# A change to a kernel

A Trainium2 kernel in Tile. Each change is traced through the code before it is run; then its result is given, and at the end why.

## The inputs

From the reference program:

~~~python
kernel_name = 'mk_adj_preln_d2_adj_512_cae5a0'
def setup_inputs(seed: int = 0):
    np.random.seed(seed)
    _w = jnp.asarray
    def _rec_inputs():
        import jax
        import jax.numpy as jnp
        _gk = jax.random.key(seed)
        x = -0.0002928 + 1 * jax.random.normal(jax.random.fold_in(_gk, 1), (4096, 512), jnp.float32)
        _w = (1.0 + jnp.arange(4096, dtype=jnp.float32)) ** -0.5
        _w = _w / _w.mean()
        _pij = jnp.clip(0.000976562 * _w[:, None] * _w[None, :], 0.0, 1.0)
        _a = jax.random.uniform(jax.random.fold_in(_gk, 2), (4096, 4096)) < _pij
        _af = _a.astype(jnp.float32)
        adj = _af
        return x, adj
    x, adj = _rec_inputs()
    def _L0_gnn_setup():
        import jax, jax.numpy as jnp
        import numpy as np
        N = 8192
        D_IN = 512
        D_OUT = 512
        NEG_BIG = -9000000000000000.0
        key = jax.random.key(seed)
        kx, ka, kw, kb, kn, ke = jax.random.split(key, 6)
        x = jax.random.normal(kx, (N, D_IN), dtype=jnp.float32)
        adj = (jax.random.uniform(ka, (N, N)) > 0.9).astype(jnp.float32)
        stdv = 1.0 / np.sqrt(D_OUT)
        weight = jax.random.uniform(kw, (D_IN, D_OUT), minval=-stdv, maxval=stdv, dtype=jnp.float32)
        bias = jax.random.uniform(kb, (D_OUT,), minval=-stdv, maxval=stdv, dtype=jnp.float32)
        node_w = jax.random.uniform(kn, (D_IN, 1), minval=-1.0, maxval=1.0, dtype=jnp.float32)
        stdv_e = 1.0 / np.sqrt(D_IN)
        edge_w = jax.random.uniform(ke, (D_IN, D_IN), minval=-stdv_e, maxval=stdv_e, dtype=jnp.float32)
        return {'x': x, 'adj': adj, 'weight': weight, 'bias': bias, 'node_w': node_w, 'edge_w': edge_w}
    _L0_gnn_all = _L0_gnn_setup()
    _L0_gnn_in = {k: v for k, v in _L0_gnn_all.items() if k in ('weight', 'bias', 'node_w', 'edge_w', )}
    del _L0_gnn_all
    def _L1_gnn_setup():
        import jax, jax.numpy as jnp
        import numpy as np
        N, IN_DIM, H, D = (4096, 512, 8, 64)
        NEG = -1000000000.0
        key = jax.random.key(seed)
        k1, k2, k3, k4, k5, k6 = jax.random.split(key, 6)
        data = jax.random.normal(k1, (N, IN_DIM), dtype=jnp.float32)
        r = jax.random.uniform(k2, (N, N), dtype=jnp.float32)
        connectivity = jnp.where(r < 0.05, 0.0, NEG).astype(jnp.float32)
        lim_w = float(np.sqrt(6.0 / (IN_DIM + H * D)))
        W = jax.random.uniform(k3, (H * D, IN_DIM), jnp.float32, -lim_w, lim_w)
        b = jnp.zeros((H * D,), jnp.float32)
        lim_p = float(np.sqrt(6.0 / (H * D + 1)))
        src_proj = jax.random.uniform(k4, (1, H, D), jnp.float32, -lim_p, lim_p)
        trg_proj = jax.random.uniform(k5, (1, H, D), jnp.float32, -lim_p, lim_p)
        return {'data': data, 'connectivity': connectivity, 'W': W, 'b': b, 'src_proj': src_proj, 'trg_proj': trg_proj}
    _L1_gnn_all = _L1_gnn_setup()
    _L1_gnn_in = {k: v for k, v in _L1_gnn_all.items() if k in ('W', 'b', 'src_proj', 'trg_proj', )}
    del _L1_gnn_all
    return {
        "x": x,
        "adj": adj,
        "L0_gnn_weight": _L0_gnn_in["weight"],
        "L0_gnn_bias": _L0_gnn_in["bias"],
        "L0_gnn_node_w": _L0_gnn_in["node_w"],
        "L0_gnn_edge_w": _L0_gnn_in["edge_w"],
        "L1_gnn_W": _L1_gnn_in["W"],
        "L1_gnn_b": _L1_gnn_in["b"],
        "L1_gnn_src_proj": _L1_gnn_in["src_proj"],
        "L1_gnn_trg_proj": _L1_gnn_in["trg_proj"],
    }
~~~

## The kernel

This version passes the check below.

~~~python
from contextlib import ExitStack
import concourse.bass as bass
import concourse.tile as tile
from concourse import bass_isa, mybir
from concourse._compat import with_exitstack
from concourse.masks import make_identity
FP = mybir.dt.float32
AF = mybir.ActivationFunctionType
ALU = mybir.AluOpType
AX = mybir.AxisListType
PSUM = bass.MemoryType.PSUM
DRAM = bass.MemoryType.DRAM
P = 128
NEG_BIG = -9000000000000000.0
EPS = 1e-5
SLOPE = 0.01
def row_bcast(ap, n, offset=0):
    return bass.AP(tensor=ap.tensor, offset=ap.offset + offset, ap=[[0, P], [1, n]])
@with_exitstack
def kernel_body(
    ctx: ExitStack,
    tc: tile.TileContext,
    x: bass.AP,
    adj: bass.AP,
    adj_t: bass.AP,
    weight: bass.AP,
    bias: bass.AP,
    node_w: bass.AP,
    edge_w: bass.AP,
    w1t: bass.AP,
    b1: bass.AP,
    src_proj: bass.AP,
    trg_proj: bass.AP,
    out: bass.AP,
):
    nc = tc.nc
    N, F = x.shape
    H, D = 8, 64
    HG = 4
    NT = N // P
    KC = F // P
    BL = 512
    NB = N // BL
    TB = BL // P
    const = ctx.enter_context(tc.tile_pool(name="const", bufs=1))
    dram = ctx.enter_context(tc.tile_pool(name="dram", bufs=1, space=DRAM))
    ident = const.tile([P, P], FP, name="ident")
    make_identity(nc, ident)
    eps = const.tile([P, 1], FP, name="eps")
    nc.vector.memset(eps, EPS)
    x1 = dram.tile([N, F], FP, name="x1")
    z_d = dram.tile([H * NT, P], FP, name="z_d")
    def relu_layernorm(h, xt, pool):
        st = pool.tile([P, 6], FP, name="st")
        nc.vector.bn_stats(st, xt)
        mv = pool.tile([P, 2], FP, name="mv")
        nc.vector.bn_aggr(mv, st)
        sd = pool.tile([P, 1], FP, name="sd")
        nc.scalar.activation(sd, mv[:, 1:2], AF.Sqrt, bias=eps)
        rs = pool.tile([P, 1], FP, name="rs")
        nc.vector.reciprocal(rs, sd)
        mr = pool.tile([P, 1], FP, name="mr")
        nc.vector.scalar_tensor_tensor(mr, mv[:, 0:1], -1.0, rs, op0=ALU.mult, op1=ALU.mult)
        nc.scalar.activation(h, xt, AF.Relu, bias=mr, scale=rs)
    e_d = dram.tile([N, N], FP, name="e_d")
    mx_d = dram.tile([NT, P], FP, name="mx_d")
    l0 = ExitStack()
    big = l0.enter_context(tc.tile_pool(name="l0", bufs=1))
    sup = big.tile([P, NT, F], FP, name="sup")
    na = big.tile([P, NT], FP, name="na")
    bias_b = big.tile([P, F], FP, name="bias_b")
    nc.scalar.dma_start(bias_b, row_bcast(bias, F))
    ones = big.tile([P, 1], FP, name="ones")
    nc.vector.memset(ones, 1.0)
    first = ExitStack()
    hep = first.enter_context(tc.tile_pool(name="het", bufs=1))
    he_t = hep.tile([P, KC, N], FP, name="he_t")
    with tc.tile_pool(name="w0", bufs=1) as wp, tc.tile_pool(name="a0", bufs=2) as ap_, tc.tile_pool(
        name="a0s", bufs=4
    ) as sp, tc.tile_pool(name="a0p", bufs=2, space=PSUM) as pp, tc.tile_pool(
        name="a0l", bufs=1, space=PSUM
    ) as lp:
        we = wp.tile([P, KC, F], FP, name="we")
        ws = wp.tile([P, KC, F], FP, name="ws")
        nw = wp.tile([P, KC], FP, name="nw")
        nc.scalar.dma_start(we, edge_w.rearrange("(k p) f -> p k f", p=P))
        nc.scalar.dma_start(ws, weight.rearrange("(k p) f -> p k f", p=P))
        nc.scalar.dma_start(nw, node_w)
        lg = lp.tile([P, NT], FP, name="lg")
        for b in range(NB):
            h_t = ap_.tile([P, KC, BL], FP, name="h_t")
            for j in range(TB):
                t = b * TB + j
                xt = sp.tile([P, F], FP, name="xt")
                nc.sync.dma_start(xt, x[t * P:(t + 1) * P, :])
                h = sp.tile([P, F], FP, name="h", bufs=2)
                relu_layernorm(h, xt, sp)
                pt = pp.tile([P, KC, P], FP, name="pt")
                for k in range(KC):
                    nc.tensor.transpose(pt[:, k, :], h[:, k * P:(k + 1) * P], ident)
                nc.vector.tensor_copy(h_t[:, :, j * P:(j + 1) * P], pt)
            for d in range(KC):
                pe = pp.tile([P, BL], FP, name="pe")
                for k in range(KC):
                    nc.tensor.matmul(pe, we[:, k, d * P:(d + 1) * P], h_t[:, k, :],
                                     start=(k == 0), stop=(k == KC - 1))
                nc.scalar.copy(he_t[:, d, b * BL:(b + 1) * BL], pe)
            for j in range(TB):
                t = b * TB + j
                ps = pp.tile([P, F], FP, name="ps")
                for k in range(KC):
                    nc.tensor.matmul(ps, h_t[:, k, j * P:(j + 1) * P], ws[:, k, :],
                                     start=(k == 0), stop=(k == KC - 1))
                for k in range(KC):
                    nc.tensor.matmul(lg[:, t:t + 1], h_t[:, k, j * P:(j + 1) * P], nw[:, k:k + 1],
                                     start=(k == 0), stop=(k == KC - 1))
                nc.vector.tensor_copy(sup[:, t, :], ps)
        m1 = sp.tile([P, 1], FP, name="m1")
        nc.vector.tensor_reduce(m1, lg, AX.X, ALU.max)
        m2 = sp.tile([P, 1], FP, name="m2")
        nc.gpsimd.partition_all_reduce(m2, m1, P, bass_isa.ReduceOp.max)
        m3 = sp.tile([P, 1], FP, name="m3")
        nc.vector.tensor_scalar(m3, m2, -1.0, None, ALU.mult)
        s1 = sp.tile([P, 1], FP, name="s1")
        nc.scalar.activation(na, lg, AF.Exp, bias=m3, accum_out=s1)
        s2 = sp.tile([P, 1], FP, name="s2")
        nc.gpsimd.partition_all_reduce(s2, s1, P, bass_isa.ReduceOp.add)
        s3 = sp.tile([P, 1], FP, name="s3")
        nc.vector.reciprocal(s3, s2)
        nc.vector.tensor_scalar(na, na, s3, None, ALU.mult)
    with tc.tile_pool(name="mx", bufs=1) as mxp, tc.tile_pool(name="b_a", bufs=6) as adjp, tc.tile_pool(
        name="b_e", bufs=4
    ) as esp, tc.tile_pool(name="b_m", bufs=2) as mkp, tc.tile_pool(name="b_s", bufs=2) as sp, tc.tile_pool(
        name="b_p", bufs=6, space=PSUM
    ) as p_e, tc.tile_pool(name="b_x", bufs=1, space=PSUM) as p_x:
        rm = mxp.tile([P, NT, NB], FP, name="rm")
        acc = mxp.tile([P, N], FP, name="acc")
        for i in range(NB):
            for j in range(i, NB):
                cols = slice(j * BL, (j + 1) * BL)
                for t in range(i * TB, (i + 1) * TB):
                    rows = slice(t * P, (t + 1) * P)
                    ar = adjp.tile([P, BL], FP, name="ar")
                    nc.sync.dma_start(ar, adj[rows, cols])
                    pe = p_e.tile([P, BL], FP, name="pe")
                    for k in range(KC):
                        nc.tensor.matmul(pe, he_t[:, k, rows], he_t[:, k, cols],
                                         start=(k == 0), stop=(k == KC - 1))
                    es = esp.tile([P, BL], FP, name="es")
                    nc.scalar.copy(es, pe)
                    nc.gpsimd.dma_start(e_d[rows, cols], es)
                    mk = mkp.tile([P, BL], FP, name="mk")
                    nc.vector.tensor_scalar(mk, ar, 0.0, NEG_BIG, ALU.is_le, ALU.mult)
                    nc.vector.tensor_tensor_reduce(mk, pe, mk, 1.0, NEG_BIG, ALU.add, ALU.max,
                                                   rm[:, t, j:j + 1])
                    if j > i:
                        ac = adjp.tile([P, BL], FP, name="ac")
                        nc.sync.dma_start(ac, adj_t[rows, cols])
                        mc = mkp.tile([P, BL], FP, name="mc")
                        nc.vector.tensor_scalar(mc, ac, 0.0, NEG_BIG, ALU.is_le, ALU.mult)
                        if t == 0:
                            nc.vector.tensor_tensor(acc[:, cols], pe, mc, ALU.add)
                        else:
                            nc.vector.tensor_tensor(mc, pe, mc, ALU.add)
                            nc.vector.tensor_tensor(acc[:, cols], acc[:, cols], mc, ALU.max)
            mx = sp.tile([P, TB], FP, name="mx")
            nc.vector.tensor_reduce(mx, rm[:, i * TB:(i + 1) * TB, i:NB], AX.X, ALU.max)
            if i > 0:
                pc = p_x.tile([P, TB, P], FP, name="pc")
                for j in range(TB):
                    t = i * TB + j
                    nc.tensor.transpose(pc[:, j, :], acc[:, t * P:(t + 1) * P], ident)
                cm = sp.tile([P, TB], FP, name="cm")
                nc.vector.tensor_reduce(cm, pc, AX.X, ALU.max)
                nc.vector.tensor_tensor(mx, mx, cm, ALU.max)
            pm = p_x.tile([TB, P], FP, name="pm")
            nc.tensor.transpose(pm, mx, ident)
            ms = sp.tile([TB, P], FP, name="ms")
            nc.vector.tensor_copy(ms, pm)
            nc.gpsimd.dma_start(mx_d[i * TB:(i + 1) * TB, :], ms)
    first.close()
    with tc.tile_pool(name="c_e", bufs=9) as etp, tc.tile_pool(name="c_b", bufs=4) as ebp, tc.tile_pool(
        name="c_a", bufs=12
    ) as adjp, tc.tile_pool(name="c_w", bufs=3) as wkp, tc.tile_pool(name="c_t", bufs=3) as atp, tc.tile_pool(
        name="c_m", bufs=2
    ) as mxp, tc.tile_pool(name="c_o", bufs=4) as iop, tc.tile_pool(name="c_s", bufs=2) as sp, tc.tile_pool(
        name="c_p", bufs=1, space=PSUM
    ) as p_o, tc.tile_pool(name="c_q", bufs=3, space=PSUM) as p_t, tc.tile_pool(
        name="c_r", bufs=1, space=PSUM
    ) as p_r, tc.manual_schedule():
        steps = [(b, m) for b in range(NB) for m in range(NT)]
        blk = {}
        src, aj, ex, at = {}, {}, {}, {}
        def rows_of(m):
            return slice(m * P, (m + 1) * P)
        def load(b, m):
            cols = slice(b * BL, (b + 1) * BL)
            if m == 0:
                mb = mxp.tile([P, BL], FP, name="mb")
                nc.gpsimd.dma_start(mb, row_bcast(mx_d, BL, b * BL))
                blk[b] = [mb, None, None, None]
            if m // TB <= b:
                et = etp.tile([P, BL], FP, name="et")
                nc.sync.dma_start(et, e_d[rows_of(m), cols])
                src[b, m] = et
            elif m % TB == 0:
                eb = ebp.tile([P, TB, BL], FP, name="eb")
                nc.sync.dma_start(eb, e_d[cols, m * P:m * P + BL].rearrange("(j p) f -> p j f", p=P))
                for i in range(TB):
                    src[b, m + i] = eb
            a = adjp.tile([P, BL], FP, name="a")
            nc.sync.dma_start(a, adj_t[rows_of(m), cols])
            aj[b, m] = a
        def turn(b, m):
            if m // TB > b:
                eb = src[b, m]
                pt = p_t.tile([P, BL], FP, name="pt")
                q = m % TB * P
                for j in range(TB):
                    nc.tensor.transpose(pt[:, j * P:(j + 1) * P], eb[:, j, q:q + P], ident)
                src[b, m] = pt
        def exps(b, m):
            mk = wkp.tile([P, BL], FP, name="mk")
            nc.vector.tensor_scalar(mk, aj[b, m], 0.0, NEG_BIG, ALU.is_le, ALU.mult)
            d = wkp.tile([P, BL], FP, name="d")
            nc.vector.tensor_tensor(d, src.pop((b, m)), blk[b][0], ALU.subtract)
            nc.vector.tensor_tensor(d, d, mk, ALU.add)
            e = wkp.tile([P, BL], FP, name="ex")
            nc.scalar.activation(e, d, AF.Exp)
            ex[b, m] = e
        def weigh(b, m):
            e = ex[b, m]
            w = atp.tile([P, BL], FP, name="at")
            nc.vector.tensor_tensor(w, e, aj.pop((b, m)), ALU.mult)
            at[b, m] = w
            if m == 0:
                return
            if m == 1:
                racc = mxp.tile([P, BL], FP, name="racc")
                blk[b][1] = racc
                nc.gpsimd.tensor_tensor(racc, ex.pop((b, 0)), e, ALU.add)
            else:
                racc = blk[b][1]
                nc.gpsimd.tensor_tensor(racc, racc, e, ALU.add)
            del ex[b, m]
        def gather(b, m):
            if m == 0:
                blk[b][2] = [p_o.tile([P, F], FP, name=f"po{j}") for j in range(TB)]
                blk[b][3] = []
                for j in range(TB):
                    xt = iop.tile([P, F], FP, name="xt")
                    nc.sync.dma_start(xt, x[rows_of(b * TB + j), :])
                    nc.gpsimd.tensor_tensor(xt, xt, bias_b, ALU.add)
                    blk[b][3].append(xt)
            mb, racc, po, xts = blk[b]
            last = m == NT - 1
            if last:
                rs = p_r.tile([P, TB], FP, name="rs")
                for j in range(TB):
                    nc.tensor.matmul(rs[:, j:j + 1], racc[:, j * P:(j + 1) * P], ones, start=True, stop=True)
                sc = sp.tile([P, TB], FP, name="sc")
                nc.vector.reciprocal(sc, rs)
                nc.vector.tensor_tensor(sc, sc, na[:, b * TB:(b + 1) * TB], ALU.mult)
            w = at.pop((b, m))
            for j in range(TB):
                nc.tensor.matmul(po[j], w[:, j * P:(j + 1) * P], sup[:, m, :], start=(m == 0), stop=last)
            if last:
                for j in range(TB):
                    ot = iop.tile([P, F], FP, name="ot")
                    nc.vector.scalar_tensor_tensor(ot, po[j], sc[:, j:j + 1], xts[j],
                                                   op0=ALU.mult, op1=ALU.add)
                    nc.gpsimd.dma_start(x1[rows_of(b * TB + j), :], ot)
        stages = ((load, 8), (turn, 3), (exps, 2), (weigh, 1), (gather, 0))
        for s in range(-8, len(steps)):
            for f, ahead in stages:
                if 0 <= s + ahead < len(steps):
                    f(*steps[s + ahead])
    l0.close()
    l1 = ctx.enter_context(tc.tile_pool(name="l1", bufs=1))
    va = l1.tile([P, NT, H, D], FP, name="va")
    g_m = l1.tile([P, H, NT], FP, name="g_m")
    d_m = l1.tile([P, H, NT], FP, name="d_m")
    gd_m = l1.tile([P, H, NT], FP, name="gd_m")
    ngd_m = l1.tile([P, H, NT], FP, name="ngd_m")
    ones = l1.tile([P, 1], FP, name="ones")
    nc.vector.memset(ones, 1.0)
    with tc.tile_pool(name="w1", bufs=1) as wp, tc.tile_pool(name="a1", bufs=3) as sp, tc.tile_pool(
        name="a1p", bufs=3, space=PSUM
    ) as pp:
        w1 = wp.tile([P, KC, F], FP, name="w1")
        nc.scalar.dma_start(w1, w1t.rearrange("(k p) f -> p k f", p=P))
        b1_b = wp.tile([P, F], FP, name="b1_b")
        nc.scalar.dma_start(b1_b, row_bcast(b1, F))
        sp_b = wp.tile([P, F], FP, name="sp_b")
        nc.scalar.dma_start(sp_b, row_bcast(src_proj, F))
        tp_b = wp.tile([P, F], FP, name="tp_b")
        nc.scalar.dma_start(tp_b, row_bcast(trg_proj, F))
        s_n = wp.tile([P, H, NT], FP, name="s_n")
        t_m = wp.tile([P, H, NT], FP, name="t_m")
        def heads(ap):
            return ap.rearrange("p (h d) -> p h d", h=H)
        for t in range(NT):
            xt = sp.tile([P, F], FP, name="xt", bufs=4)
            nc.sync.dma_start(xt, x1[t * P:(t + 1) * P, :])
            h = sp.tile([P, F], FP, name="h")
            relu_layernorm(h, xt, sp)
            pt = pp.tile([P, KC, P], FP, name="pt")
            for k in range(KC):
                nc.tensor.transpose(pt[:, k, :], h[:, k * P:(k + 1) * P], ident)
            h_t = sp.tile([P, KC, P], FP, name="h_t")
            nc.scalar.copy(h_t, pt)
            pd = pp.tile([P, F], FP, name="pd")
            for k in range(KC):
                nc.tensor.matmul(pd, h_t[:, k, :], w1[:, k, :], start=(k == 0), stop=(k == KC - 1))
            v = va[:, t, :, :]
            nc.vector.tensor_tensor(v, heads(pd), heads(b1_b), ALU.add)
            for prj, dst in ((sp_b, s_n), (tp_b, t_m)):
                pr = sp.tile([P, H, D], FP, name="pr")
                nc.gpsimd.tensor_tensor(pr, v, heads(prj), ALU.mult)
                nc.vector.tensor_reduce(dst[:, :, t], pr, AX.X, ALU.add)
        tm1 = wp.tile([P, H], FP, name="tm1")
        nc.vector.tensor_reduce(tm1, t_m, AX.X, ALU.max)
        tmx = wp.tile([P, H], FP, name="tmx")
        nc.gpsimd.partition_all_reduce(tmx, tm1, P, bass_isa.ReduceOp.max)
        tmx_b = tmx.unsqueeze(2).to_broadcast([P, H, NT])
        nc.vector.tensor_tensor(s_n, s_n, tmx_b, ALU.add)
        nc.vector.tensor_scalar(s_n, s_n, 0.0, None, ALU.max)
        nc.scalar.activation(s_n, s_n, AF.Exp, scale=-(1.0 - SLOPE))
        nc.vector.tensor_tensor(t_m, t_m, tmx_b, ALU.subtract)
        nc.scalar.activation(g_m, t_m, AF.Exp, scale=1.0 - SLOPE)
        nc.scalar.activation(d_m, t_m, AF.Exp, scale=SLOPE)
        nc.vector.tensor_tensor(gd_m, g_m, d_m, ALU.mult)
        nc.vector.tensor_scalar(ngd_m, gd_m, -1.0, None, ALU.mult)
        s_f = s_n.rearrange("p h t -> p (h t)")
        for c in range(H * NT // P):
            pz = pp.tile([P, KC, P], FP, name="pt")
            nc.tensor.transpose(pz[:, 0, :], s_f[:, c * P:(c + 1) * P], ident)
            zs = sp.tile([P, P], FP, name="zs")
            nc.vector.tensor_copy(zs, pz[:, 0, :])
            nc.sync.dma_start(z_d[c * P:(c + 1) * P, :], zs)
        for t in range(NT):
            for g in range(0, H, HG):
                v = va[:, t, g + 1:g + HG, :]
                dt_ = d_m[:, g + 1:g + HG, t:t + 1]
                nc.vector.tensor_tensor(v, v, dt_.to_broadcast([P, HG - 1, D]), ALU.mult)
    WL = 1024
    HV = WL // BL
    WT = WL // P
    with tc.tile_pool(name="e", bufs=5) as ep, tc.tile_pool(name="z", bufs=2) as zp, tc.tile_pool(
        name="rl", bufs=2
    ) as rlp, tc.tile_pool(name="p", bufs=8) as prp, tc.tile_pool(name="ac", bufs=2) as acp, tc.tile_pool(
        name="io1", bufs=1
    ) as iop, tc.tile_pool(name="os", bufs=1) as osp, tc.tile_pool(name="s1", bufs=2) as sp, tc.tile_pool(
        name="p_v", bufs=1, space=PSUM
    ) as p_v, tc.tile_pool(name="p_t1", bufs=1, space=PSUM) as p_t, tc.manual_schedule():
        groups = [(b, g) for b in range(N // WL) for g in range(H // HG)]
        steps = [(i, m) for i in range(len(groups)) for m in range(NT)]
        zs_, ex, rl, pr, acc, pv, late = {}, {}, {}, {}, {}, {}, {}
        def load(i, m):
            b, g = groups[i]
            e = ep.tile([P, WL], FP, name="e")
            nc.sync.dma_start(e, adj_t[m * P:(m + 1) * P, b * WL:(b + 1) * WL])
            ex[i, m] = e
            if m == 0:
                z = zp.tile([P, HG, WL], FP, name="z")
                nc.gpsimd.dma_start(z, bass.AP(
                    tensor=z_d.tensor, offset=z_d.offset + g * HG * N + b * WL,
                    ap=[[0, P], [N, HG], [1, WL]]))
                zs_[i] = z
        def exps(i, m):
            g = groups[i][1]
            e = ex[i, m]
            nc.scalar.activation(e, e, AF.Exp)
            h = g * HG
            r = rlp.tile([P, WL], FP, name="rl")
            nc.scalar.activation(r, zs_[i][:, 0, :], AF.Relu,
                                 bias=ngd_m[:, h, m:m + 1], scale=d_m[:, h, m:m + 1])
            rl[i, m] = r
        def weigh(i, m):
            g = groups[i][1]
            e = ex.pop((i, m))
            for k in range(HG):
                h = g * HG + k
                w = prp.tile([P, WL], FP, name="pr")
                if k < 1:
                    nc.vector.scalar_tensor_tensor(w, rl.pop((i, m)), gd_m[:, h, m:m + 1], e,
                                                   op0=ALU.add, op1=ALU.mult)
                    if m == 0:
                        acc[i] = acp.tile([P, WL], FP, name="acc")
                    elif m == 1:
                        nc.vector.tensor_tensor(acc[i], pr[i, 0, k], w, ALU.add)
                    else:
                        nc.vector.tensor_tensor(acc[i], acc[i], w, ALU.add)
                else:
                    nc.vector.scalar_tensor_tensor(w, zs_[i][:, k, :], g_m[:, h, m:m + 1], e,
                                                   op0=ALU.max, op1=ALU.mult)
                pr[i, m, k] = w
        def gather(i, m):
            b, g = groups[i]
            if m == 0:
                pv[i] = ([[p_v.tile([P, BL], FP, name=f"pv{c}{q}") for q in range(HV)] for c in range(2)],
                         [p_v.tile([P, BL], FP, name=f"dn{q}") for q in range(HV + 1)])
            v, dn = pv[i]
            flags = dict(start=(m == 0), stop=(m == NT - 1))
            for c in range(2):
                for q in range(HV):
                    for k in (2 * c, 2 * c + 1):
                        r = slice(k % 2 * D, k % 2 * D + D)
                        nc.tensor.matmul(v[c][q][r, :], va[:, m, g * HG + k, :],
                                         pr[i, m, k][:, q * BL:(q + 1) * BL], **flags)
            for q in range(HV):
                for k in (2, 3):
                    r = slice(k % 2 * D, k % 2 * D + D)
                    d = d_m[:, g * HG + k, m:m + 1]
                    nc.tensor.matmul(dn[q][r, :], d.to_broadcast([P, D]),
                                     pr[i, m, k][:, q * BL:(q + 1) * BL], **flags)
            for q in range(HV):
                d = d_m[:, g * HG + 1, m:m + 1]
                nc.tensor.matmul(dn[HV][q * D:(q + 1) * D, :], d.to_broadcast([P, D]),
                                 pr[i, m, 1][:, q * BL:(q + 1) * BL], **flags)
            for k in range(HG):
                pr.pop((i, m - 1, k), None)
            if m == NT - 1:
                os_ = [osp.tile([P, WL], FP, name=f"os{c}") for c in range(3)]
                for c in range(3):
                    for q in range(HV):
                        nc.scalar.copy(os_[c][:, q * BL:(q + 1) * BL], (v[c] if c < 2 else dn)[q])
                od = osp.tile([P, BL], FP, name="od")
                nc.scalar.copy(od, dn[HV])
                late[i] = os_ + [od]
        def finish(i):
            b, g = groups[i]
            os_ = late.pop(i)
            rows = slice(b * WL, (b + 1) * WL)
            cols = slice(g * HG * D, (g + 1) * HG * D)
            y = iop.tile([P, WT, HG, D], FP, name="y")
            nc.gpsimd.dma_start(y, x1[rows, cols].rearrange("(j p) (h d) -> p j h d", p=P, h=HG))
            rd = sp.tile([P, WT, HG], FP, name="rd")
            ps = p_t.tile([P, WT], FP, name="pt")
            for j in range(WT):
                nc.tensor.matmul(ps[:, j:j + 1], acc[i][:, j * P:(j + 1) * P], ones, start=True, stop=True)
            nc.vector.reciprocal(rd[:, :, 0], ps)
            yield
            pt = p_t.tile([P, WT // HV, P], FP, name="pt")
            for q in range(WT // HV):
                nc.tensor.transpose(pt[:, q, :], os_[3][:, q * P:(q + 1) * P], ident)
            nc.vector.reciprocal(rd[:, :, 1].rearrange("p (k q) -> p q k", k=HV),
                                 pt.rearrange("p q (k d) -> p q k d", k=HV)[:, :, :, 0])
            yield
            for j in range(0, WT, 4):
                pt = p_t.tile([P, 4, P], FP, name="pt")
                for q in range(4):
                    nc.tensor.transpose(pt[:, q, :], os_[2][:, (j + q) * P:(j + q + 1) * P], ident)
                nc.vector.reciprocal(rd[:, j:j + 4, 2:4],
                                     pt.rearrange("p q (k d) -> p q k d", k=2)[:, :, :, 0])
                yield
            for j in range(0, WT, 2):
                pt = p_t.tile([P, 2, HG, D], FP, name="pt")
                for q in range(2):
                    for c in range(2):
                        nc.tensor.transpose(pt[:, q, 2 * c:2 * c + 2, :].rearrange("p k d -> p (k d)"),
                                            os_[c][:, (j + q) * P:(j + q + 1) * P], ident)
                o = sp.tile([P, 2, HG, D], FP, name="o")
                nc.vector.tensor_tensor(o, pt, rd[:, j:j + 2, :].unsqueeze(3).to_broadcast([P, 2, HG, D]),
                                        ALU.mult)
                nc.vector.tensor_tensor(y[:, j:j + 2], y[:, j:j + 2], o, ALU.add)
                if j + 2 < WT:
                    yield
            nc.gpsimd.dma_start(out[rows, cols].rearrange("(j p) (h d) -> p j h d", p=P, h=HG), y)
        stages = ((load, 4), (exps, 2), (weigh, 1), (gather, 0))
        for s in range(-4, len(steps)):
            for f, ahead in stages:
                if 0 <= s + ahead < len(steps):
                    f(*steps[s + ahead])
            if s > NT and s % NT == 1:
                ending = finish(s // NT - 1)
            if s > NT and s % NT >= 1:
                next(ending, None)
        for _ in finish(len(groups) - 1):
            pass
def kernel(**inputs):
    import numpy as np
    import concourse.bacc as bacc
    from concourse.bass_utils import run_bass_kernel_spmd
    def c(a):
        return np.ascontiguousarray(a)
    g = {k: np.asarray(v) for k, v in inputs.items()}
    arrays = {
        "x": c(g["x"]),
        "adj": c(g["adj"]),
        "adj_t": c(g["adj"].T),
        "weight": c(g["L0_gnn_weight"]),
        "bias": c(g["L0_gnn_bias"]),
        "node_w": c(g["L0_gnn_node_w"].reshape(-1, P).T),
        "edge_w": c(g["L0_gnn_edge_w"]),
        "w1t": c(g["L1_gnn_W"].T),
        "b1": c(g["L1_gnn_b"]),
        "src_proj": c(g["L1_gnn_src_proj"].reshape(-1)),
        "trg_proj": c(g["L1_gnn_trg_proj"].reshape(-1)),
    }
    arrays = {f"in_{k}_dram": v for k, v in arrays.items()}
    nc = bacc.Bacc("TRN2", target_bir_lowering=False, num_devices=1)
    args = [nc.dram_tensor(k, v.shape, mybir.dt.from_np(v.dtype), kind="ExternalInput").ap()
            for k, v in arrays.items()]
    args.append(nc.dram_tensor("out_0_dram", g["x"].shape, FP, kind="ExternalOutput").ap())
    with tile.TileContext(nc) as tc:
        kernel_body(tc, *args)
    r = run_bass_kernel_spmd(nc, [arrays], core_ids=[0])
    return r.results[0]["out_0_dram"]
~~~

## The check

Each version is built for the chip and then run in the instruction-level simulator with its race detector on. The run must end, and the outputs must be finite and agree with the reference within bounds. A version can fail by a data race, a semaphore race, a deadlock, NaN or inf, wrong values, a read of memory that it has not written, or a refusal by the build. The simulator fills memory that was never written with NaN and refuses most reads of bytes that still belong to an earlier tile. Tile gives a tile its slot at its first write; tiles of one tag take their slots in the order in which the code first writes them, while other ready work may be reordered; a deadlock over slots is found when the kernel is built. The race detector takes semaphore waits and drains, with what follows from them, as order. Queue order serves between TensorE's matmuls and transposes, except in the row-tile case below; on another engine it does not order a compute instruction's write after an earlier compute instruction's read, whatever the distance. It also counts as data races, when nothing orders them, two engines on one PSUM bank and 32-partition quadrant, reads included; two matmuls from different row tiles of one tiling mode into one bank and quadrant; and two Pool instructions in which different Q7 cores both read or both write the same 16 partitions, the cores being counted from each operand's start partition. A wait on an engine's compute instruction covers its earlier compute instructions. Most reads of SBUF or PSUM bytes last written under another tensor's name are refused, padding included.

## Change 1, to the kernel above

~~~diff
--- before.py
+++ after.py
@@ -258,23 +258,34 @@
                 rs = p_r.tile([P, TB], FP, name="rs")
                 for j in range(TB):
                     nc.tensor.matmul(rs[:, j:j + 1], racc[:, j * P:(j + 1) * P], ones, start=True, stop=True)
-                sc = sp.tile([P, TB], FP, name="sc")
-                nc.vector.reciprocal(sc, rs)
-                nc.vector.tensor_tensor(sc, sc, na[:, b * TB:(b + 1) * TB], ALU.mult)
             w = at.pop((b, m))
             for j in range(TB):
                 nc.tensor.matmul(po[j], w[:, j * P:(j + 1) * P], sup[:, m, :], start=(m == 0), stop=last)
             if last:
                 for j in range(TB):
-                    ot = iop.tile([P, F], FP, name="ot")
-                    nc.vector.scalar_tensor_tensor(ot, po[j], sc[:, j:j + 1], xts[j],
-                                                   op0=ALU.mult, op1=ALU.add)
-                    nc.gpsimd.dma_start(x1[rows_of(b * TB + j), :], ot)
+                    oc = iop.tile([P, F], FP, name="oc")
+                    nc.scalar.copy(oc, po[j])
+                    left.append((b * TB + j, oc, rs if j == 0 else None, xts[j]))
+        left, scale = [], {}
+        def finish():
+            t, oc, rs, xt = left.pop(0)
+            b, j = divmod(t, TB)
+            if j == 0:
+                sc = sp.tile([P, TB], FP, name="sc")
+                nc.vector.reciprocal(sc, rs)
+                nc.vector.tensor_tensor(sc, sc, na[:, b * TB:(b + 1) * TB], ALU.mult)
+                scale[b] = sc
+            nc.vector.scalar_tensor_tensor(oc, oc, scale[b][:, j:j + 1], xt, op0=ALU.mult, op1=ALU.add)
+            nc.gpsimd.dma_start(x1[rows_of(t), :], oc)
         stages = ((load, 8), (turn, 3), (exps, 2), (weigh, 1), (gather, 0))
         for s in range(-8, len(steps)):
             for f, ahead in stages:
                 if 0 <= s + ahead < len(steps):
                     f(*steps[s + ahead])
+                if f is weigh and left and s % NT > 1:
+                    finish()
+        while left:
+            finish()
     l0.close()
     l1 = ctx.enter_context(tc.tile_pool(name="l1", bufs=1))
     va = l1.tile([P, NT, H, D], FP, name="va")
~~~

### Trace

1. The diff, hunk by hunk.
- Hunk a: the `sc` tile, `reciprocal(sc, rs)` and the product with `na` leave `gather`. Touches tag `sc` (pool `c_s`, 2 slots) and the reader of `rs` (pool `c_r`, PSUM, 1 slot).
- Hunk b: tag `ot` goes and tag `oc` arrives (pool `c_o`, 4 slots, `[128, 512]` fp32). `nc.scalar.copy(oc, po[j])` now reads PSUM tags `po0` to `po3`. An entry per `j` is pushed on `left`.
- Hunk c: new `finish()`, which builds `sc` at `j == 0`, scales `oc` in place with `xt`, and stores `x1[rows_of(t), :]`.
- Hunk d: `finish()` is called after `weigh` when `left and s % NT > 1`, and `left` is drained after the loop.

2. Numbers. N = 4096, NT = 32, NB = 8, TB = 4, `len(steps)` = 256. `gather(b, m)` runs at s = 32b + m, last among the stages. `left` is bound before the loop, so the closure in `gather` finds it.

3. When does `finish()` run? The test sits inside the `for f` loop and fires once per trip, after `weigh`.
- s = -8 to 31: `left` is empty at the `weigh` point. `gather(0, 31)` pushes t = 0, 1, 2, 3 at the end of s = 31.
- s = 32 and 33: `s % NT` is 0 and 1, so there is no call.
- s = 34, 35, 36, 37: t = 0, 1, 2, 3 are finished.
- Middle: block 3 is pushed at s = 127 and finished at s = 130 to 133.
- Last: block 7 is pushed at s = 255, and `while left` finishes t = 28 to 31.

All 32 row tiles of `x1` are stored once. `divmod(t, TB)` returns the b and j of the push, and `rs` is non-None exactly at `j == 0`.

4. Arithmetic and operands. Before, the result was `po[j] * sc[:, j] + xts[j]`. Now `oc` is an fp32 copy of `po[j]`, and the result is `oc * scale[b][:, j] + xt`, the same values. ScalarE may read PSUM and writes SBUF. In `scalar_tensor_tensor(oc, oc, ..., xt)` both tensor inputs and the pointer scalar are in SBUF from partition 0, and the output overlaps the input exactly. `oc` is written whole by the copy before its first read. Tag `oc` replaces `ot` at 2 KiB × 4, so space is unchanged.

5. PSUM. Banks are `po0` to `po3` (4), `pt` (3) and `rs` (1), 8 in all as before. Do two engines meet on one bank? `po[j]` is written by TensorE up to `stop=last` and then read by ScalarE alone, a dependency on the same tile. The `po` tiles of block b+1 are first written at s = 32(b+1), and need only those copies. `rs` of block 0 is written at s = 31 and read by VectorE at s = 34. The next `rs` is written at s = 63, after that read in code order, so the single slot is free in time.

6. Tags `sc`, `oc` and `racc`. `sc` has 2 slots. It is written at s = 34, last read at s = 37, and the next is written at s = 66. The four `oc` of block 0 fill 4 slots at s = 31 and are released by the stores of s = 34 to 37; the next four are written at s = 63. The last read of `racc` is still the `rs` matmuls at m = 31. These three close on those trip numbers.

7. Tag `xt` (pool `c_o`, `bufs=4`). Its last read moved from `gather(b, 31)` to `finish()`. Do the next block's tiles find slots? At `m == 0`, `gather` makes four tiles:
`xt = iop.tile([P, F], FP, name="xt")`, `nc.sync.dma_start(xt, x[...])`, `nc.gpsimd.tensor_tensor(xt, xt, bias_b, ALU.add)`.
- s = 0: the four `xt` of block 0 take all 4 slots.
- s = 32: `gather(1, 0)` writes four more. Formerly the readers of block 0 stood at s = 31, ahead of these writes.
- Now the readers stand at s = 34 to 37, behind them. At s = 32 eight `xt` are live in code order against 4 slots.

So the load of block 1's `xt[0]` waits on the release of block 0's `xt[0]`, whose last reader is written two trips later. The same holds at s = 64, 96, up to 224.

8. Is that wait a cycle? The section runs under `tc.manual_schedule()`, whose definition is not among the printed lines. The staged loop, the `ahead` offsets and the new `s % NT > 1` placement all set instruction order by code position. If the scheduler itself follows code order, it reaches the `xt` load at s = 32 with no free slot, and the releasing instruction comes later; it cannot go on. If only each engine's order is kept, the cycle has to be traced through the queues.

9. The queues. The Trainium skill, page "PSUM — Partial Sum Buffer", states that the VectorE and GpSimdE queues are strict FIFO. Page "DMA: Bandwidth & Descriptors" states that a semaphore wait for a DMA happens on the issuing sequencer before dispatch.
- Sync: the blocked `xt` load at s = 32 holds back the loads from s = 33 on, which are steps 41 and later.
- VectorE before the `finish()` calls of s = 34 to 37 runs `exps` up to step 39 and `weigh` up to step 38. Loads up to step 40 were issued before the block, so Sync alone closes no cycle.
- GpSimd: the four `tensor_tensor(xt, xt, bias_b)` at s = 32 wait on their loads. Behind them stand the `racc` adds of `weigh` step 34 (s = 33), step 35 (s = 34) and onward, and the `x1` stores.

10. Does VectorE need those stalled adds before it frees the slots? Tag `ex` has 3 slots (`c_w`), and each `e` is released by its `racc` add. `ex` 32 and 33 are released by the add of `weigh` step 33 at s = 32, which is ahead of the block. `ex` 34, 35 and 36 then take the three slots.
- `finish` t = 0 at s = 34 follows `weigh` step 35, which needs `ex` 35. It can run and frees one `xt` slot, so GpSimd passes its first `xt` add.
- s = 35: `exps` step 37 needs the slot of `ex` 34. That slot is released by the add of s = 33, which is behind all four `xt` adds. `finish` t = 1 follows `weigh` step 36 only, so it can run, and the second add passes.
- s = 36: `weigh` step 37 on VectorE reads `ex` 37 and stands before `finish` t = 2. `ex` 37 needs the slot of `ex` 34. That needs GpSimd to get past the third `xt` add, which needs its load, which needs the slot released by `finish` t = 2.

The cycle closes: `finish` t = 2 → `weigh` 37 → `ex` 37 → add of step 34 → third `xt` add → third `xt` load → `finish` t = 2.

11. Remaining places. Layer 1 reads `x1` after all the stores, through the same DRAM tile. `na` is read before `l0.close()`. The new ScalarE copies sit between `Exp` calls on other tiles and share no bytes with them.

12. Weighing. Values, operands, PSUM banks and space hold. The fault is tag `xt`, with 4 slots and readers moved behind the next block's writes. Under code order it gives a slot cycle at the first block boundary, by either reading in steps 8 to 10, and the build should find it before any data moves. Only free reordering inside the manual schedule would let the version through. The forecast is a deadlock over slots.

Verdict before the run: it deadlocks (chance of passing: 10 in 100).

### Result

The version deadlocked.

~~~text
DeadlockException: Deadlock detected!
Tile ex_4833 (needed by I-4834, InstActivation from kernel.py::229) is waiting for a slot of tag 'ex' (without tag= or offset=, a tile's tag is its name) of pool 'c_w' (bufs=3); all of that tag's slots are held by ex_4763, ex_4796, ex_4812.
Tile xt_4779 (needed by I-4780, InstDMACopy from kernel.py::252) is waiting for a slot of tag 'xt' (without tag= or offset=, a tile's tag is its name) of pool 'c_o' (bufs=4); all of that tag's slots are held by xt_4068, xt_4071, xt_4773, xt_4776.
If the tiles on a line above must be live at the same time, raise bufs= for their tag or give some of them another tag.
  line 517, in kernel: with tile.TileContext(nc) as tc:
~~~

## Trying a fix

Steps 7 to 10 found this fault: `xt` of pool `c_o` has 4 slots, two blocks' tiles overlap from s = 32, and the waiting `ex` and `xt` lines are the two ends of that cycle. A repair must supply eight `xt` slots, which leaves the deferred epilogue in place.

~~~diff
--- before.py
+++ after.py
@@ -249,5 +249,5 @@
                 blk[b][3] = []
                 for j in range(TB):
-                    xt = iop.tile([P, F], FP, name="xt")
+                    xt = iop.tile([P, F], FP, name="xt", bufs=8)
                     nc.sync.dma_start(xt, x[rows_of(b * TB + j), :])
                     nc.gpsimd.tensor_tensor(xt, xt, bias_b, ALU.add)
~~~

Block 1 takes the second four slots at s = 32, and block 2 asks for the first four only at s = 64, after the readers at s = 34 to 37. The cost is 8 KiB per partition: roughly 189 KiB becomes 197 KiB, under the usable 208 KiB. Tags `oc`, `sc` and `rs` are reused only after their last readers. A race hidden behind the deadlock is the remaining risk, and it looks small. Chance of passing: 92 in 100.

The patched version passed the check.

The patched version passed, so eight `xt` slots remove the deadlock, and no race hid behind it in the simulator; it was not run on a chip. The patch cures the fault for the check and adds no order. It keeps the deferred `finish()` whole and gives up 8 KiB per partition. That a repair "must supply eight `xt` slots" is too strict. Eight is the count at which no load of the next block waits for `finish()`. In step 10 the first two `xt` adds pass with four slots, so by the same trace six slots would also break the cycle; that version was not run. The run does not print the space total, so 197 KiB stays a count from the code. No other printed tag needs the same mend.

## Why change 1 failed

The rule that decides the case comes from the message: a tile waits until its tag has a free slot. The code order of VectorE and GpSimd, kept under `tc.manual_schedule()`, turns that wait into a cycle. Before the change the last readers of a block's `xt` tiles stood at its `m == NT - 1`, ahead of the next block's writes at `m == 0`, so four slots were enough.

On a chip. The build stops while the instructions are being ordered, so no program exists and nothing reaches a chip.

The trace in hindsight. Steps 7 and 10 decided the case, and both hold. Step 8 left open what `tc.manual_schedule()` does, which is not printed. The result narrows that doubt: the build did not stop at the first `xt` load, and no reordering broke the cycle, so the per-queue reading of steps 9 and 10 is the one that fits. The trace named no second fault, and the patched version keeps `oc`, `sc` and `rs` as steps 5 and 6 closed them.

To carry over. When a change defers the last reader of a tile past the point where the next block writes tiles of the same tag, count the live tiles against `bufs` at that trip. If they exceed it, follow each engine's queue from the blocked write to the releasing reader, through other small tags such as `ex`.
